# Reordering the drain of the second layer: the last tile's normalised transposes and low split move earlier, the transpose code becomes a shared helper, and one early tap of the first layer moves

A Trainium2 kernel in raw Bass, reviewed for correctness before it was run.

## The reference

~~~python
import numpy as np
import jax
import jax.numpy as jnp
def _softmax(x, axis=-1):
    return jax.nn.softmax(x, axis=axis)
def _gelu(x):
    return jax.nn.gelu(x, approximate=True)
def _silu(x):
    return jax.nn.silu(x)
def _sigmoid(x):
    return jax.nn.sigmoid(x)
def _layernorm(x, axis=-1, eps=1e-05):
    m = jnp.mean(x, axis=axis, keepdims=True)
    v = jnp.var(x, axis=axis, keepdims=True)
    return (x - m) / jnp.sqrt(v + eps)
def _scatter_add(tgt, idx, src, axis=0):
    return tgt.at[idx].add(src)
def _segment_sum(src, seg, n):
    return jax.ops.segment_sum(src, seg, n)
kernel_name = 'mk_conv_seq_d2_conv_nhwc384_r4_8acd6d'
def setup_inputs(seed: int=0):
    np.random.seed(seed)
    _w = jnp.asarray
    def _rec_inputs():
        import jax
        import jax.numpy as jnp
        _gk = jax.random.key(seed)
        x = -0.0002221 + 1 * jax.random.normal(jax.random.fold_in(_gk, 1), (16, 16, 16, 96), jnp.float32)
        return x
    x = _rec_inputs()
    def _L0_conv_setup():
        import jax, jax.numpy as jnp
        import numpy as np
        DECAY = 0.6
        GAIN = 0.4
        def _layernorm(x, g, b, eps=1e-05):
            m = x.mean(-1, keepdims=True)
            v = x.var(-1, keepdims=True)
            return (x - m) * jax.lax.rsqrt(v + eps) * g + b
        def _ema_scan(x, axis, reverse=False):
            a = jnp.full_like(x, DECAY)
            b = GAIN * x
            def comb(c1, c2):
                a1, b1 = c1
                a2, b2 = c2
                return (a1 * a2, a2 * b1 + b2)
            _, y = jax.lax.associative_scan(comb, (a, b), axis=axis, reverse=reverse)
            return y
        key = jax.random.key(seed)
        B, H, W, D = (16, 16, 16, 96)
        inner = 2 * D
        hidden = 4 * D
        ks = jax.random.split(key, 12)
        s = 0.02
        return {'x': jax.random.normal(ks[0], (B, H, W, D), jnp.float32), 'n1_g': jnp.ones((D,), jnp.float32), 'n1_b': jnp.zeros((D,), jnp.float32), 'w_in': s * jax.random.normal(ks[1], (D, inner), jnp.float32), 'b_in': jnp.zeros((inner,), jnp.float32), 'k_conv': s * jax.random.normal(ks[2], (3, 3, 1, inner), jnp.float32), 'on_g': jnp.ones((inner,), jnp.float32), 'on_b': jnp.zeros((inner,), jnp.float32), 'w_out': s * jax.random.normal(ks[3], (inner, D), jnp.float32), 'b_out': jnp.zeros((D,), jnp.float32), 'n2_g': jnp.ones((D,), jnp.float32), 'n2_b': jnp.zeros((D,), jnp.float32), 'w1': s * jax.random.normal(ks[4], (D, hidden), jnp.float32), 'b1': jnp.zeros((hidden,), jnp.float32), 'w2': s * jax.random.normal(ks[5], (hidden, D), jnp.float32), 'b2': jnp.zeros((D,), jnp.float32)}
    _L0_conv_all = _L0_conv_setup()
    _L0_conv_in = {k: v for k, v in _L0_conv_all.items() if k in ('n1_g', 'n1_b', 'w_in', 'b_in', 'k_conv', 'on_g', 'on_b', 'w_out', 'b_out', 'n2_g', 'n2_b', 'w1', 'b1', 'w2', 'b2')}
    del _L0_conv_all
    def _L1_conv_setup():
        import jax, jax.numpy as jnp
        import numpy as np
        B, H, W, C, T = (16, 32, 32, 96, 8)
        HID = int(4.0 * C)
        EPS = 1e-06
        def _ln(x, scale, bias):
            mu = jnp.mean(x, axis=-1, keepdims=True)
            var = jnp.mean(jnp.square(x - mu), axis=-1, keepdims=True)
            return (x - mu) * jax.lax.rsqrt(var + EPS) * scale + bias
        key = jax.random.key(seed)
        ks = jax.random.split(key, 8)
        w = lambda k, shape: jax.random.normal(k, shape, jnp.float32) * 0.02
        return {'x': jax.random.normal(ks[0], (B, H, W, C), jnp.float32), 'norm1_scale': jnp.ones((C,), jnp.float32), 'norm1_bias': jnp.zeros((C,), jnp.float32), 'Wu': w(ks[1], (C, C)), 'bu': jnp.zeros((C,), jnp.float32), 'Wg': w(ks[2], (C, C)), 'bg': jnp.zeros((C,), jnp.float32), 'A': w(ks[3], (C, C)), 'norm2_scale': jnp.ones((C,), jnp.float32), 'norm2_bias': jnp.zeros((C,), jnp.float32), 'mlp_w1': w(ks[4], (C, HID)), 'mlp_b1': jnp.zeros((HID,), jnp.float32), 'mlp_w2': w(ks[5], (HID, C)), 'mlp_b2': jnp.zeros((C,), jnp.float32)}
    _L1_conv_all = _L1_conv_setup()
    _L1_conv_in = {k: v for k, v in _L1_conv_all.items() if k in ('norm1_scale', 'norm1_bias', 'Wu', 'bu', 'Wg', 'bg', 'A', 'norm2_scale', 'norm2_bias', 'mlp_w1', 'mlp_b1', 'mlp_w2', 'mlp_b2')}
    del _L1_conv_all
    return {'x': x, 'L0_conv_n1_g': _L0_conv_in['n1_g'], 'L0_conv_n1_b': _L0_conv_in['n1_b'], 'L0_conv_w_in': _L0_conv_in['w_in'], 'L0_conv_b_in': _L0_conv_in['b_in'], 'L0_conv_k_conv': _L0_conv_in['k_conv'], 'L0_conv_on_g': _L0_conv_in['on_g'], 'L0_conv_on_b': _L0_conv_in['on_b'], 'L0_conv_w_out': _L0_conv_in['w_out'], 'L0_conv_b_out': _L0_conv_in['b_out'], 'L0_conv_n2_g': _L0_conv_in['n2_g'], 'L0_conv_n2_b': _L0_conv_in['n2_b'], 'L0_conv_w1': _L0_conv_in['w1'], 'L0_conv_b1': _L0_conv_in['b1'], 'L0_conv_w2': _L0_conv_in['w2'], 'L0_conv_b2': _L0_conv_in['b2'], 'L1_conv_norm1_scale': _L1_conv_in['norm1_scale'], 'L1_conv_norm1_bias': _L1_conv_in['norm1_bias'], 'L1_conv_Wu': _L1_conv_in['Wu'], 'L1_conv_bu': _L1_conv_in['bu'], 'L1_conv_Wg': _L1_conv_in['Wg'], 'L1_conv_bg': _L1_conv_in['bg'], 'L1_conv_A': _L1_conv_in['A'], 'L1_conv_norm2_scale': _L1_conv_in['norm2_scale'], 'L1_conv_norm2_bias': _L1_conv_in['norm2_bias'], 'L1_conv_mlp_w1': _L1_conv_in['mlp_w1'], 'L1_conv_mlp_b1': _L1_conv_in['mlp_b1'], 'L1_conv_mlp_w2': _L1_conv_in['mlp_w2'], 'L1_conv_mlp_b2': _L1_conv_in['mlp_b2']}
def reference(x, L0_conv_n1_g, L0_conv_n1_b, L0_conv_w_in, L0_conv_b_in, L0_conv_k_conv, L0_conv_on_g, L0_conv_on_b, L0_conv_w_out, L0_conv_b_out, L0_conv_n2_g, L0_conv_n2_b, L0_conv_w1, L0_conv_b1, L0_conv_w2, L0_conv_b2, L1_conv_norm1_scale, L1_conv_norm1_bias, L1_conv_Wu, L1_conv_bu, L1_conv_Wg, L1_conv_bg, L1_conv_A, L1_conv_norm2_scale, L1_conv_norm2_bias, L1_conv_mlp_w1, L1_conv_mlp_b1, L1_conv_mlp_w2, L1_conv_mlp_b2):
    import jax
    import jax.numpy as jnp
    def _L0_conv_ref(x, n1_g, n1_b, w_in, b_in, k_conv, on_g, on_b, w_out, b_out, n2_g, n2_b, w1, b1, w2, b2):
        import jax, jax.numpy as jnp
        import numpy as np
        DECAY = 0.6
        GAIN = 0.4
        def _layernorm(x, g, b, eps=1e-05):
            m = x.mean(-1, keepdims=True)
            v = x.var(-1, keepdims=True)
            return (x - m) * jax.lax.rsqrt(v + eps) * g + b
        def _ema_scan(x, axis, reverse=False):
            a = jnp.full_like(x, DECAY)
            b = GAIN * x
            def comb(c1, c2):
                a1, b1 = c1
                a2, b2 = c2
                return (a1 * a2, a2 * b1 + b2)
            _, y = jax.lax.associative_scan(comb, (a, b), axis=axis, reverse=reverse)
            return y
        inner = w_in.shape[1]
        h = _layernorm(x, n1_g, n1_b)
        p = h @ w_in + b_in
        local = jax.lax.conv_general_dilated(p, k_conv, window_strides=(1, 1), padding='SAME', dimension_numbers=('NHWC', 'HWIO', 'NHWC'), feature_group_count=inner)
        lr = _ema_scan(local, axis=2)
        rl = _ema_scan(local, axis=2, reverse=True)
        tb = _ema_scan(local, axis=1)
        bt = _ema_scan(local, axis=1, reverse=True)
        mixed = 0.25 * (lr + rl + tb + bt) + local
        mixed = _layernorm(mixed, on_g, on_b)
        x = x + (mixed @ w_out + b_out)
        h2 = _layernorm(x, n2_g, n2_b)
        m = jax.nn.gelu(h2 @ w1 + b1, approximate=False) @ w2 + b2
        return x + m
    def _L1_conv_ref(x, norm1_scale, norm1_bias, Wu, bu, Wg, bg, A, norm2_scale, norm2_bias, mlp_w1, mlp_b1, mlp_w2, mlp_b2):
        import jax, jax.numpy as jnp
        import numpy as np
        B, H, W, C, T = (16, 32, 32, 96, 8)
        HID = int(4.0 * C)
        EPS = 1e-06
        def _ln(x, scale, bias):
            mu = jnp.mean(x, axis=-1, keepdims=True)
            var = jnp.mean(jnp.square(x - mu), axis=-1, keepdims=True)
            return (x - mu) * jax.lax.rsqrt(var + EPS) * scale + bias
        xn = _ln(x, norm1_scale, norm1_bias)
        u = jnp.einsum('bhwc,cd->bhwd', xn, Wu) + bu
        g = jax.nn.sigmoid(jnp.einsum('bhwc,cd->bhwd', xn, Wg) + bg)
        def step(h, _):
            h = g * jnp.einsum('bhwc,cd->bhwd', h, A) + (1.0 - g) * u
            return (h, None)
        h_last, _ = jax.lax.scan(step, jnp.zeros_like(u), None, length=T)
        x = x + h_last
        xn2 = _ln(x, norm2_scale, norm2_bias)
        m = jax.nn.gelu(jnp.einsum('bhwc,cf->bhwf', xn2, mlp_w1) + mlp_b1)
        m = jnp.einsum('bhwf,fc->bhwc', m, mlp_w2) + mlp_b2
        return x + m
    def _gn(v, G=32, eps=1e-05):
        B_, H_, W_, C_ = v.shape
        g = v.reshape(B_, H_, W_, G, C_ // G)
        m = jnp.mean(g, axis=(1, 2, 4), keepdims=True)
        s = jnp.var(g, axis=(1, 2, 4), keepdims=True)
        return ((g - m) / jnp.sqrt(s + eps)).reshape(v.shape)
    def _ln_c(v, eps=1e-06):
        m = jnp.mean(v, axis=-1, keepdims=True)
        s = jnp.var(v, axis=-1, keepdims=True)
        return (v - m) / jnp.sqrt(s + eps)
    def _ln_t(v, eps=1e-05):
        m = jnp.mean(v, axis=-1, keepdims=True)
        s = jnp.var(v, axis=-1, keepdims=True)
        return (v - m) / jnp.sqrt(s + eps)
    def _to_tokens(v):
        B_, H_, W_, C_ = v.shape
        return v.reshape(B_, H_ * W_, C_)
    def _from_tokens(t, like):
        return t.reshape(like.shape)
    x = _L0_conv_ref(x, L0_conv_n1_g, L0_conv_n1_b, L0_conv_w_in, L0_conv_b_in, L0_conv_k_conv, L0_conv_on_g, L0_conv_on_b, L0_conv_w_out, L0_conv_b_out, L0_conv_n2_g, L0_conv_n2_b, L0_conv_w1, L0_conv_b1, L0_conv_w2, L0_conv_b2)
    x = _L1_conv_ref(x, L1_conv_norm1_scale, L1_conv_norm1_bias, L1_conv_Wu, L1_conv_bu, L1_conv_Wg, L1_conv_bg, L1_conv_A, L1_conv_norm2_scale, L1_conv_norm2_bias, L1_conv_mlp_w1, L1_conv_mlp_b1, L1_conv_mlp_w2, L1_conv_mlp_b2)
    return x
_drawn_inputs = setup_inputs
def setup_inputs(seed=0):
    import zlib
    import numpy as np
    out = dict(_drawn_inputs(seed))
    spreads = {'L0_conv_n1_g': (1.0, 0.2),
     'L0_conv_n1_b': (0.0, 0.1),
     'L0_conv_b_in': (0.0, 0.1),
     'L0_conv_on_g': (1.0, 0.2),
     'L0_conv_on_b': (0.0, 0.298),
     'L0_conv_b_out': (0.0, 0.1),
     'L0_conv_n2_g': (1.0, 0.6),
     'L0_conv_n2_b': (0.0, 0.8),
     'L0_conv_b1': (0.0, 0.439),
     'L0_conv_b2': (0.0, 0.1),
     'L1_conv_norm1_scale': (1.0, 0.6),
     'L1_conv_norm1_bias': (0.0, 0.8),
     'L1_conv_bu': (0.0, 0.1),
     'L1_conv_bg': (0.0, 0.8),
     'L1_conv_norm2_scale': (1.0, 0.6),
     'L1_conv_norm2_bias': (0.0, 0.8),
     'L1_conv_mlp_b1': (0.0, 0.384),
     'L1_conv_mlp_b2': (0.0, 0.1)}
    factors = {'L1_conv_Wg': 5.197, 'L1_conv_A': 4.928}
    for name, (base, spread) in spreads.items():
        noise = np.random.default_rng([zlib.crc32(name.encode()), seed]).standard_normal(out[name].shape)
        drawn = base * np.exp(spread * noise) if base else spread * noise
        out[name] = jnp.asarray(drawn.astype(out[name].dtype))
    for name, factor in factors.items():
        out[name] = (out[name] * factor).astype(out[name].dtype)
    return out
~~~

## The kernel before

This version passed the check below.

Parts that the change does not touch are left out, as marked.

~~~python
from contextlib import ExitStack
import concourse.bass as bass
from concourse import mybir
F32 = mybir.dt.float32
F32R = mybir.dt.float32r
ALU = mybir.AluOpType
ACT = mybir.ActivationFunctionType
IMAGES, SIDE, D = 16, 16, 96
INNER, HIDDEN, STEPS = 2 * D, 4 * D, 8
DECAY, GAIN = 0.6, 0.4
P = 128
TOKENS = SIDE * SIDE
TILES = IMAGES // 2
TILE = 2 * TOKENS
CHUNKS = TILE // P
HB = INNER - P
HJ = HIDDEN // P
ROW = SIDE + 1
IMG = ROW * ROW
LEAD = ROW + 1
TAPS = [(dy, dx) for dy in (-1, 0, 1) for dx in (-1, 0, 1)]
EPS0, EPS1 = 1e-5, 1e-6
COLS = (["n1_g", "n1_b", "b_inA", "b_inB"] + [f"kA{t}" for t in range(9)] + [f"kB{t}" for t in range(9)]
# ... lines 24 to 28 left out
def tile_known(t):
    return not isinstance(t, int) or 0 <= t < TILES
def is_last(t):
    return isinstance(t, int) and t == TILES - 1
def wait(engine, sem, count):
    if not isinstance(count, int) or count > 0:
        engine.wait_ge(sem, count)
def build(nc, x, cols_d, rows_d, w0_d, w1_d, mix_d, ident_d, out):
    x_d = x.rearrange("(t i p) f -> t p i f", i=2, p=P)
    out_d = out.rearrange("(t i p) f -> t p i f", i=2, p=P)
    with ExitStack() as ctx:
        def sb(name, cols, dt=F32, rows=P):
            return ctx.enter_context(nc.sbuf_tensor(name, [rows, cols], dt))
        def sem(name):
            return ctx.enter_context(nc.semaphore(name))
        bank = [ctx.enter_context(nc.psum_tensor(f"bank{b}", [P, 512], F32)) for b in range(8)]
# ... lines 45 to 60 left out
        B = {n: bias[:, k:k + 1] for k, n in enumerate(
# ... lines 62 to 71 left out
        power, minus, eps0, eps1 = (sb(n, 4) for n in ("power", "minus", "eps0", "eps1"))
        xn1, xn2, xn3, xn4 = (sb(f"xn{k}", CHUNKS * D) for k in (1, 2, 3, 4))
        xc1, xc2, xc3, xc4 = (sb(f"xc{k}", TILE) for k in (1, 2, 3, 4))
        xh1, xh2, xh3, xh4 = (sb(f"xh{k}", TILE, F32R) for k in (1, 2, 3, 4))
        xl1, xl2, xl3, xl4 = (sb(f"xl{k}", TILE, F32R) for k in (1, 2, 3, 4))
        SPAN_A, SPAN_B = LEAD + 2 * IMG + LEAD, LEAD + IMG + LEAD
        pA, pB = sb("pA", SPAN_A), sb("pB", SPAN_B)
# ... lines 79 to 87 left out
        s = {n: sem(n) for n in (
# ... lines 89 to 93 left out
            "hid_psum", "gelu_done", "w2_done", "x3_ready",
            "bn3_step", "mv3_ready", "ln3_step", "xn3_ready", "tr3_done", "x3_split", "x3_lo", "ugv_psum",
            "ugv_ready", "bits_set", "seeded", "step_done", "q_ready", "h8_ready", "trh_done", "x4_ready",
            "bn4_step", "mv4_ready", "ln4_step", "xn4_ready", "x4b_ready", "tr4_done", "x4_split", "x4_lo",
            "hid1_psum", "gelu1_done", "m2_done", "y_ready", "y_stored")}
        block = ctx.enter_context(nc.Block())
        def x_tile(t):
# ... lines 101 to 147 left out
        def _(pool):
# ... lines 149 to 154 left out
            def split_low(lo, v, hi):
                return pool.tensor_tensor(lo[0:D, :], v[0:D, :], hi[0:D, :].bitcast(F32), ALU.subtract)
            def inverse_std(rs, mv, eps, step, done):
                pool.tensor_tensor(rs[:, :], mv[:, 1:8:2], eps[:, :], ALU.add).then_inc(step, 1)
# ... lines 159 to 170 left out
            def body0(i):
# ... lines 172 to 197 left out
                if tile_known(c):
                    pool.wait_ge(s["x_loaded"], 16 * c + 16)
                    if isinstance(i, int) and i == 0:
                        pool.wait_ge(s["prep"], PREP_BROW)
                    wait(pool, s["x2_ready"], 4 * c)
# ... lines 203 to 210 left out
            def ln3_low(f):
                if tile_known(f):
                    pool.wait_ge(s["x3_split"], 2 * f + 2)
                    wait(pool, s["ugv_psum"], 3 * f)
                    split_low(xl3, xc3, xh3).then_inc(s["x3_lo"], 1)
# ... lines 216 to 222 left out
            def body1(i):
                n, f, m = i + 2, i + 1, i - 1
                if tile_known(m):
                    pool.wait_ge(s["mv4_ready"], 4 * m + 4)
                    wait(pool, s["xn4_ready"], 4 * m)
                    inverse_std(rs4, mv4, eps1, s["ln4_step"], 2 * m)
                ln3_std(n)
                ln3_low(f)
                if tile_known(m):
                    wait(pool, s["y_ready"], m)
                    add_row(x4b[:, :], x4[:, :], rows[:, 2 * D:3 * D], s["x4b_ready"])
                if tile_known(m) and not is_last(m):
                    pool.wait_ge(s["x4_split"], 2 * m + 2)
                    wait(pool, s["hid1_psum"], 3 * m)
                    split_low(xl4, xc4, xh4).then_inc(s["x4_lo"], 1)
            run(pool, body0, body1, head)
        @block.scalar
        def _(act):
# ... lines 241 to 252 left out
            def split3(f):
                if tile_known(f):
                    act.wait_ge(s["tr3_done"], f + 1)
                    wait(act, s["x3_lo"], f)
                    wait(act, s["ugv_psum"], 3 * f)
                    split_high(xc3[0:D, :], xh3[0:D, :], bank[T_BANK][0:D, :], s["x3_split"])
            def normalize1(n):
                if not tile_known(n):
                    return
                act.wait_ge(s["ln1_step"], 4 * n + 4)
# ... lines 263 to 268 left out
            def padded_images(f):
                if not tile_known(f):
                    return
                act.wait_ge(s["p_psum"], 2 * f + 2)
                if isinstance(f, int) and f == 0:
                    act.wait_ge(s["pads_zero"], 4)
                    act.wait_ge(s["prep"], PREP_BIAS0)
# ... lines 276 to 287 left out
            def body0(i):
                n, f, m, g = i + 2, i + 1, i - 1, i - 2
                if tile_known(m):
                    for k in range(2):
# ... lines 292 to 294 left out
                        act.activation(local[:, k * 384:(k + 1) * 384], bank[4 + k][:, 0:384],
                                       ACT.Copy).then_inc(s["local_ready"], 1)
                if isinstance(i, int) and i == TILES:
                    split3(0)
                if tile_known(f):
# ... lines 300 to 317 left out
                if tile_known(m):
# ... lines 319 to 321 left out
                    act.activation(mcB[:, :], bank[5][:, 0:TOKENS], ACT.Copy).then_inc(s["mc_ready"], 1)
                first_w_in = isinstance(i, int) and i == -1
                if first_w_in:
                    padded_images(f)
                else:
                    normalize1(n)
                if tile_known(g) and not is_last(g):
                    gelu0(g, (6, 7, 6))
                if not first_w_in:
                    padded_images(f)
                else:
                    normalize1(n)
            def body1(i):
                f, c, m, g = i + 1, i, i - 1, i - 2
                def seed(k):
                    if tile_known(c):
                        if isinstance(i, int) and i == 0 and k < 2:
                            act.wait_ge(s["bits_set"], 2 * k + 2)
                        for h in range(2):
                            if k != 1:
                                wait(act, s["q_ready"], QS * c + (2 * k - 2 + h if k else h - 1))
                            act.activation(rec(k, h), vh[0:D, half(h)], ACT.Copy).then_inc(s["seeded"], 1)
                def gelu(j):
                    if tile_known(g):
                        if j == 0:
                            wait(act, s["m2_done"], g)
                        act.wait_ge(s["hid1_psum"], 3 * g + j + 1)
                        act.activation(hid1[:, j * TILE:(j + 1) * TILE], bank[M1_BANK[j]][:, :],
                                       ACT.Gelu_apprx_tanh, bias=B[f"m1_{j}"]).then_inc(s["gelu1_done"], 1)
# ... lines 351 to 366 left out
                seed(1)
                if isinstance(i, int) and i == 0:
                    seed(2)
                    gelu0(TILES - 1, M1_BANK)
                    act.preload_act_table(ACT.Gelu_apprx_tanh)
                else:
                    gelu(0)
                    gelu(1)
# ... lines 375 to 380 left out
                if tile_known(m):
                    act.wait_ge(s["tr4_done"], m + 1)
                    wait(act, s["x4_lo"], m)
                    wait(act, s["hid1_psum"], 3 * m)
                    split_high(xc4[0:D, :], xh4[0:D, :], bank[T_BANK][0:D, :], s["x4_split"])
                seed(6)
            act.preload_act_table(ACT.Gelu)
            run(act, body0, body1)
        @block.vector
        def _(dve):
# ... lines 391 to 405 left out
            def split_weight(v, hi, lo, width, done):
# ... lines 407 to 409 left out
                return prep(dve.tensor_tensor(lo[0:D, 0:width], v[0:D, 0:width],
                                              hi[0:D, 0:width].bitcast(F32), ALU.subtract))
            def w0s(name, n=P):
                return w0[0:n, W0[name][0]:W0[name][1]]
            def w1s(name, n=P):
                return w1[0:n, W1[name][0]:W1[name][1]]
            def scaled(res, v, factor, scale2=None):
                return prep(dve.tensor_scalar(res, v, factor, scale2, ALU.mult, ALU.bypass if scale2 is None else ALU.mult))
            def setup_w_in():
                dve.wait_ge(s["cols_loaded"], 16)
# ... lines 420 to 449 left out
            def setup1():
                dve.wait_ge(s["w1_loaded"], 16)
                prep(dve.tensor_tensor(a_i[0:D, :], w1s("A", D), ident[0:D, 0:D], ALU.subtract))
                done = scaled(a_half[0:D, :], w1s("A", D), 0.5)
                dve.wait_ge(s["prep_psum"], 4)
# ... lines 455 to 479 left out
            def normalize(xn, v, mv, rs, ready):
                for k in range(CHUNKS):
                    dve.tensor_scalar(xn[:, k * D:(k + 1) * D], v[:, k * D:(k + 1) * D],
                                      mv[:, 2 * k:2 * k + 1], rs[:, k:k + 1],
                                      ALU.subtract, ALU.mult).then_inc(ready, 1)
            def ln3_stats(n, between=lambda h: None):
                dve.wait_ge(s["x3_ready"], n + 1)
                wait(dve, s["ln3_step"], 2 * n)
                wait(dve, s["xn3_ready"], 4 * n)
                xt = x_tile(n)
                stats(st3, mv3, lambda k: xt[:, k * D:(k + 1) * D], s["bn3_step"], s["mv3_ready"], n, between)
            def ln3_normalize(n):
                if tile_known(n):
                    dve.wait_ge(s["ln3_step"], 2 * n + 2)
                    wait(dve, s["tr3_done"], n)
                    normalize(xn3, x_tile(n), mv3, rs3, s["xn3_ready"])
            def head(i):
                if i == TILES - 2:
                    ln3_stats(0)
                if i == TILES - 1:
                    ln3_normalize(0)
                    ln3_stats(1)
                if i == TILES:
                    ln3_normalize(1)
            def body0(i):
                n, c, m, e = i + 2, i, i - 1, i - 3
                def tap(k, groups=(0, 1)):
                    if not tile_known(c):
                        return
                    for grp in groups:
                        acc, src = tap_views(k)[grp]
                        if k == 1:
                            dve.wait_ge(s["tap0_done"], 2 * c + 1 + grp)
                        else:
                            dve.wait_ge(s["conv_step"], 16 * c + 2 * k - 3 + grp)
                        dve.scalar_tensor_tensor(out=acc, in0=src, scalar=col(f"k{'AB'[grp]}{k}"), in1=acc,
                                                 op0=ALU.mult, op1=ALU.add).then_inc(s["conv_step"], 1)
                if isinstance(i, int) and i == -1:
                    setup_w_in()
                if isinstance(i, int) and i == 2:
                    setup2()
                if tile_known(n):
                    dve.wait_ge(s["x_loaded"], 16 * n + 16)
                    wait(dve, s["ln1_step"], 4 * n)
                    xt = x_tile(n)
                    stats(st1, mv1, lambda k: xt[:, k * D:(k + 1) * D], s["bn1_step"], s["mv1_ready"], n,
                          between=lambda grp: tap(1, [grp]))
                else:
                    tap(1)
                if isinstance(i, int) and i == -1:
                    setup0()
                tap(2)
                tap(3)
                if tile_known(e):
                    residual3(e, bank[7])
                if isinstance(i, int) and i == 1:
                    setup1()
                early = 6 if isinstance(i, int) and i == 1 else 4
                for k in range(4, early + 1):
                    tap(k)
                if tile_known(m):
                    dve.wait_ge(s["mixed_ready"], 2 * m + 2)
                    wait(dve, s["lnm_step"], 2 * m)
                    stats(stm, mvm, lambda k: mixed[:, (k % 2) * 384 + (k // 2) * INNER:(k % 2) * 384 + (k // 2 + 1) * INNER],
                          s["bnm_step"], s["mvm_ready"], m, between=lambda grp: tap(early + 1, [grp]))
                else:
                    tap(early + 1)
                for k in range(early + 2, 8):
                    tap(k)
                if tile_known(m):
                    dve.wait_ge(s["xb_ready"], m + 1)
                    dve.wait_ge(s["lnm_step"], 2 * m + 2)
                    wait(dve, s["xn2_ready"], 4 * m)
                    wait(dve, s["x2b_ready"], m)
                    dve.wait_ge(s["wout_done"], m + 1)
                    for k in range(CHUNKS):
                        dve.scalar_tensor_tensor(out=x2[:, k * D:(k + 1) * D], in0=bank[1][:, k * D:(k + 1) * D],
                                                 scalar=rsm[:, k:k + 1], in1=xb[:, k * D:(k + 1) * D],
                                                 op0=ALU.mult, op1=ALU.add).then_inc(s["x2_ready"], 1)
                    wait(dve, s["ln2_step"], 3 * m)
                    dve.wait_ge(s["x2_ready"], 4 * m + 4)
                    stats(st2, mv2, lambda k: x2[:, k * D:(k + 1) * D], s["bn2_step"], s["mv2_ready"], m,
                          between=lambda grp: tap(8, [grp]))
                else:
                    tap(8)
            def body1(i):
                n, c, m, g = i + 2, i, i - 1, i - 2
                def step(k, halves=(0, 1)):
                    if tile_known(c):
                        for h in halves:
                            dve.wait_ge(s["step_done"], 14 * c + 2 * k + h + 1)
                            dve.scalar_tensor_tensor(out=q[0:D, half(h)], in0=th[0:D, half(h)], scalar=1.0,
                                                     in1=rec(k, h), op0=ALU.add, op1=ALU.mult)\
                               .then_inc(s["q_ready"], 1)
                if tile_known(c):
                    dve.wait_ge(s["ugv_ready"], 3 * c + 3)
                    dve.scalar_tensor_tensor(out=q[0:D, :], in0=th[0:D, :], scalar=1.0, in1=nu[0:D, :],
                                             op0=ALU.add, op1=ALU.mult).then_inc(s["q_ready"], 1)
                if tile_known(m):
                    dve.wait_ge(s["trh_done"], m + 1)
                    wait(dve, s["xn4_ready"], 4 * m)
                    wait(dve, s["x4b_ready"], m)
                    dve.tensor_tensor(x4[:, :], bank[T_BANK][:, 0:384], x_tile(m), ALU.add).then_inc(s["x4_ready"], 1)
                    wait(dve, s["ln4_step"], 2 * m)
                    dve.wait_ge(s["x4_ready"], m + 1)
                    stats(st4, mv4, lambda k: x4[:, k * D:(k + 1) * D], s["bn4_step"], s["mv4_ready"], m,
                          between=lambda h: step(0, [h]))
                else:
                    step(0)
                step(1)
                if tile_known(n):
                    ln3_stats(n, between=lambda h: step(2, [h]))
                else:
                    step(2)
                step(3)
                if tile_known(m):
                    dve.wait_ge(s["ln4_step"], 2 * m + 2)
                    wait(dve, s["tr4_done"], m)
                    normalize(xn4, x4, mv4, rs4, s["xn4_ready"])
                step(4)
                if tile_known(g):
                    dve.wait_ge(s["x4b_ready"], g + 1)
                    wait(dve, s["y_stored"], 16 * g)
                    dve.wait_ge(s["m2_done"], g + 1)
                    dve.tensor_tensor(y[:, :], bank[V_BANK][:, 0:384], x4b[:, :], ALU.add).then_inc(s["y_ready"], 1)
                if isinstance(i, int) and i == 0:
                    residual3(TILES - 1, bank[V_BANK])
                step(5)
                ln3_normalize(n)
                step(6)
                if is_last(m):
                    dve.wait_ge(s["x4_split"], 2 * m + 2)
                    dve.wait_ge(s["hid1_psum"], 3 * m)
                    dve.tensor_tensor(xl4[0:D, :], xc4[0:D, :], xh4[0:D, :].bitcast(F32), ALU.subtract)\
                       .then_inc(s["x4_lo"], 1)
                if tile_known(c):
                    wait(dve, s["trh_done"], c)
                    dve.wait_ge(s["q_ready"], QS * c + QS)
                    dve.scalar_tensor_tensor(out=h8[0:D, :], in0=nu[0:D, :], scalar=-2.0, in1=q[0:D, :],
                                             op0=ALU.mult, op1=ALU.add).then_inc(s["h8_ready"], 1)
            run(dve, body0, body1, head)
        @block.tensor
        def _(pe):
            def wc0(name, lo=0, hi=None, n=P):
                a, b = W0[name]
                return w0[0:n, a + lo:b if hi is None else a + hi]
            def wc1(name, lo=0, hi=None, n=P):
                a, b = W1[name]
                return w1[0:n, a + lo:b if hi is None else a + hi]
            def setup_bias():
                pe.wait_ge(s["cols_loaded"], 16)
                pe.wait_ge(s["w0_loaded"], 16)
                pe.matmul(bank[4][:, 0:1], wc0("w_in", 0, 128, D), col("n1_b", D), start=True, stop=True)
                pe.matmul(bank[4][:, 1:2], wc0("w_in", 128, 256, D), col("n1_b", D), start=True, stop=False)
                pe.matmul(bank[4][:, 1:2], wc0("w_in", 256, 384, D), col("n1_b", D), start=False, stop=True)
                pe.wait_ge(s["w0_loaded2"], 16)
                for j in range(HJ):
                    last = pe.matmul(bank[4][:, 2 + j:3 + j], wc0("w1", j * P, (j + 1) * P, D), col("n2_b", D),
                                     start=True, stop=True)
                last.then_inc(s["prep_psum"], 1)
            def setup_w_out():
                pe.wait_ge(s["prep"], PREP_WOUT)
                pe.matmul(bank[5][:, 0:D], onbA[:, :], wc0("w_outA"), start=True, stop=False)
                pe.matmul(bank[5][:, 0:D], onbB[0:HB, :], wc0("w_outB", n=HB), start=False, stop=True)\
                  .then_inc(s["prep_psum"], 1)
                pe.matmul(bank[6][:, 0:D], ones[:, :], woA_f[:, :], start=True, stop=False)
                pe.matmul(bank[6][:, 0:D], ones[0:HB, :], woB_f[0:HB, :], start=False, stop=True)\
                  .then_inc(s["prep_psum"], 1)
            def setup1():
                pe.wait_ge(s["w1_loaded"], 16)
                pe.transpose(bank[7][0:D, 0:D], wc1("Wu", n=D), ident[0:D, 0:D]).then_inc(s["prep_psum"], 1)
                pe.matmul(bank[6][0:D, 0:1], wc1("Wu", n=D), col("c3", D), start=True, stop=True)
                pe.matmul(bank[6][0:D, 1:2], wc1("Wg", n=D), col("c3", D), start=True, stop=True)
                for j in range(HJ):
                    last = pe.matmul(bank[6][:, 2 + j:3 + j], wc1("m1", j * P, (j + 1) * P, D), col("c4", D),
                                     start=True, stop=True)
                last.then_inc(s["prep_psum"], 1)
            def setup2():
                pe.wait_ge(s["prep"], PREP_BU)
                pe.matmul(bank[7][0:D, P:P + D], wuT[0:D, :], a_i[0:D, :], start=True, stop=True)
                pe.matmul(bank[7][0:D, 2 * P:2 * P + 1], a_i[0:D, :], B["u"][0:D], start=True, stop=True)\
                  .then_inc(s["prep_psum"], 1)
            def transposes(dst, src, done):
                for k in range(CHUNKS):
                    last = pe.transpose(dst[0:D, k * P:(k + 1) * P], src[:, k * D:(k + 1) * D], ident[:, :])
                last.then_inc(done, 1)
            def three_passes(dst, wh, wl, xh, xl, first=True, last=True):
                pe.matmul(dst, wh, xh, start=first, stop=False)
                pe.matmul(dst, wh, xl, start=False, stop=False)
# ... lines 669 to 686 left out
            def ln3_transposes(f):
                pe.wait_ge(s["xn3_ready"], 4 * f + 4)
                wait(pe, s["x4_ready"], f - 1)
                transposes(bank[T_BANK], xn3, s["tr3_done"])
            def ugv(f, k):
                if k == 0:
                    pe.wait_ge(s["x3_lo"], f + 1)
                    pe.wait_ge(s["x3_split"], 2 * f + 2)
                    if isinstance(f, int) and f == 0:
                        pe.wait_ge(s["p_ready"], 2 * TILES)
                        pe.wait_ge(s["gelu_done"], 3 * TILES - 3)
                    elif isinstance(f, int) and f == 1:
                        pe.wait_ge(s["x3_ready"], TILES)
                    else:
                        wait(pe, s["y_ready"], f - 2)
                w = slice((2, 1, 0)[k] * D, ((2, 1, 0)[k] + 1) * D)
                three_passes(bank[(V_BANK, G_BANK, U_BANK)[k]][0:D, :], w3_h[0:D, w], w3_l[0:D, w],
                             xh3[0:D, :], xl3[0:D, :]).then_inc(s["ugv_psum"], 1)
            def body0(i):
                f, m, g, e = i + 1, i - 1, i - 2, i - 3
                if isinstance(i, int) and i == 1:
                    pe.wait_ge(s["prep"], PREP_WOC)
                if tile_known(e):
                    mlp2(e, 0, bank[7])
                if tile_known(m):
                    wait(pe, s["mc_ready"], 2 * m)
                    for grp, parts in enumerate((((0, cA, 0), (2, cA, 2 * P + SIDE)), ((1, cB, 0),))):
# ... lines 714 to 718 left out
                        last.then_inc(s["cT_done"], 1)
                if isinstance(i, int) and i == -1:
                    setup_bias()
                if tile_known(f):
                    pe.wait_ge(s["xn1_ready"], 4 * f + 4)
                    wait(pe, s["x1_split"], 2 * f)
                    if isinstance(i, int) and i == -1:
                        pe.wait_ge(s["ident_loaded"], 16)
                    transposes(bank[0], xn1, s["trx_done"])
                if isinstance(i, int) and i == -1:
                    setup_w_out()
                if isinstance(i, int) and i == 1:
                    setup1()
                if tile_known(e):
                    mlp2(e, 1, bank[7])
                    mlp2(e, 2, bank[7])
                if isinstance(i, int) and i == TILES:
                    ln3_transposes(0)
                if isinstance(i, int) and i == TILES + 1:
                    for k in range(3):
                        ugv(0, k)
                if tile_known(m):
                    pe.wait_ge(s["local_ready"], 2 * m + 2)
                    if isinstance(i, int) and i == 1:
                        pe.wait_ge(s["mix_loaded"], 16)
                    for a in range(2):
# ... lines 745 to 748 left out
                        last.then_inc(s["mix_done"], 1)
                if isinstance(i, int) and i == 1:
                    setup2()
                if tile_known(g):
# ... lines 753 to 757 left out
                    for im in range(2):
                        for a in range(2):
                            src = mixed[:, a * 384 + 2 * P * im:a * 384 + 2 * P * im + P]
                            k = 2 * im + a
                            pe.transpose(bank[4][:, k * P:(k + 1) * P], src, ident[:, :])
                    for a in range(2):
                        last = pe.transpose(bank[5][:, a * P:(a + 1) * P], mixed[:, a * 384 + P:a * 384 + 2 * P],
                                            ident[:, :])
                    last.then_inc(s["mtr_done"], 1)
                if tile_known(f):
                    pe.wait_ge(s["x1_lo"], f + 1)
                    pe.wait_ge(s["x1_split"], 2 * f + 2)
                    if isinstance(i, int) and i == -1:
                        pe.wait_ge(s["prep"], PREP_WIN)
                    wait(pe, s["p_ready"], 2 * f)
                    three_passes(bank[2][:, :], wi_h[0:D, 0:P], wi_l[0:D, 0:P], xh1[0:D, :], xl1[0:D, :])\
                        .then_inc(s["p_psum"], 1)
                    for im in range(2):
                        w = slice(P * (im + 1), P * (im + 2))
                        x_ = slice(TOKENS * im, TOKENS * (im + 1))
                        last = three_passes(bank[3][:, 0:TOKENS], wi_h[0:D, w], wi_l[0:D, w], xh1[0:D, x_],
                                            xl1[0:D, x_], first=(im == 0), last=(im == 1))
                    last.then_inc(s["p_psum"], 1)
                if tile_known(m):
                    pe.wait_ge(s["mc_ready"], 2 * m + 2)
                    wait(pe, s["x2_split"], 2 * m)
                    for k in range(CHUNKS):
                        im, a = k // 2, k % 2
                        pe.matmul(bank[1][:, k * D:(k + 1) * D], mcA[:, k * P:(k + 1) * P], woA[:, :],
                                  start=True, stop=False)
                        last = pe.matmul(bank[1][:, k * D:(k + 1) * D], mcB[:, a * P:(a + 1) * P],
                                         (woB0, woB1)[im][:, :], start=False, stop=True)
                    last.then_inc(s["wout_done"], 1)
                if tile_known(g) and not is_last(g):
                    if isinstance(i, int) and i == 2:
                        pe.wait_ge(s["prep"], PREP_ALL)
                    mlp1(g, 0, bank[6])
                    wait(pe, s["x3_ready"], g)
                    mlp1(g, 1, bank[7])
                    pe.wait_ge(s["gelu_done"], 3 * g + 1)
                    mlp1(g, 2, bank[6])
            def head(i):
                if i != TILES + 1:
                    return
                for k in range(2):
                    for h in range(2):
                        if k == 0:
                            pe.wait_ge(s["mc_ready"], 2 * TILES)
                        elif h == 0:
                            pe.wait_ge(s["x3_ready"], TILES - 1)
                        else:
                            pe.wait_ge(s["x2_split"], 2 * TILES)
                        pe.matmul(rec(k, h), a_half[0:D, :], xc1[0:D, half(h)], start=True, stop=True)\
                          .then_inc(s["bits_set"], 1)
            def body1(i):
                f, c, m, g = i + 1, i, i - 1, i - 2
                def step(k):
                    if tile_known(c):
                        for h in range(2):
                            pe.wait_ge(s["seeded"], 14 * c + 2 * k + h + 1)
                            pe.wait_ge(s["q_ready"], QS * c + max(2 * k + h, 1))
                            pe.matmul(rec(k, h), a_half[0:D, :], q[0:D, half(h)], start=False, stop=True,
                                      skip_group_check=True).then_inc(s["step_done"], 1)
                def m1(j):
                    if isinstance(i, int) and i == 0:
                        pe.wait_ge(s["ugv_ready"], j + 1)
                        mlp1(TILES - 1, j, bank[M1_BANK[j]])
                    if tile_known(g):
                        if j == 0:
                            pe.wait_ge(s["x4_lo"], g + 1)
                            pe.wait_ge(s["x4_split"], 2 * g + 2)
                        if tile_known(c):
                            pe.wait_ge(s["ugv_ready"], 3 * c + j + 1)
                        elif j == 0:
                            pe.wait_ge(s["y_ready"], g)
                        w = slice(P * j, P * (j + 1))
                        three_passes(bank[M1_BANK[j]][:, :], m1_h[0:D, w], m1_l[0:D, w], xh4[0:D, :], xl4[0:D, :])\
                            .then_inc(s["hid1_psum"], 1)
                def m2(j):
                    if isinstance(i, int) and i == 0:
                        mlp2(TILES - 1, j, bank[V_BANK])
                    if tile_known(g):
                        pe.wait_ge(s["gelu1_done"], 3 * g + j + 1)
                        for k in range(CHUNKS):
                            last = pe.matmul(bank[V_BANK][:, k * D:(k + 1) * D],
                                             hid1[:, j * TILE + k * P:j * TILE + (k + 1) * P],
                                             wc1("m2", j * D, (j + 1) * D), start=(j == 0 and k == 0),
                                             stop=(j == HJ - 1), skip_group_check=True)
                        if j == HJ - 1:
                            last.then_inc(s["m2_done"], 1)
                if tile_known(m):
                    pe.wait_ge(s["h8_ready"], m + 1)
                    wait(pe, s["x4_split"], 2 * m)
                    for k in range(CHUNKS):
                        last = pe.transpose(bank[T_BANK][:, k * D:(k + 1) * D], h8[0:D, k * P:(k + 1) * P],
                                            ident[0:D, 0:D])
                    last.then_inc(s["trh_done"], 1)
                m1(0)
                m1(1)
                step(0)
                m1(2)
                step(1)
                if tile_known(f):
                    ln3_transposes(f)
                m2(0)
                step(2)
                m2(1)
                step(3)
                m2(2)
                step(4)
                if tile_known(m):
                    pe.wait_ge(s["xn4_ready"], 4 * m + 4)
                    pe.wait_ge(s["x4_ready"], m + 1)
                    if tile_known(f):
                        pe.wait_ge(s["x3_split"], 2 * f + 2)
                    transposes(bank[T_BANK], xn4, s["tr4_done"])
                step(5)
                if tile_known(f):
                    ugv(f, 0)
                step(6)
                if tile_known(f):
                    ugv(f, 1)
                    ugv(f, 2)
            run(pe, body0, body1, head)
QS = 2 * STEPS - 1
T_BANK = 0
V_BANK, G_BANK, U_BANK = M1_BANK = 2, 3, 6
REC_BANK = (4, 7, 5, 1)
PREP_WIN = 3
PREP_WOUT = 7
PREP_BIAS0 = 12
PREP_BROW = 13
PREP_WOC = 16
PREP_W1 = 19
PREP_WUT = 22
PREP_BU = 23
PREP_BG = 24
PREP_ALL = 37
VECTORS = {
    "n1_g": "L0_conv_n1_g", "n1_b": "L0_conv_n1_b", "n2_g": "L0_conv_n2_g", "n2_b": "L0_conv_n2_b",
    "s3": "L1_conv_norm1_scale", "c3": "L1_conv_norm1_bias", "bu": "L1_conv_bu", "bg": "L1_conv_bg",
    "s4": "L1_conv_norm2_scale", "c4": "L1_conv_norm2_bias"}
def kernel(**inputs):
    import numpy as np
    import concourse.bacc as bacc
    from concourse.bass_utils import run_bass_kernel_spmd
    a = {k: np.asarray(v) for k, v in inputs.items()}
    cols = np.zeros((P, len(COLS)), np.float32)
    def put(name, v):
        cols[:len(v), COLS.index(name)] = v
    def put_inner(name, v):
        k = {"k": lambda g: name.replace("?", g)}["k"]
        put(k("A"), v[:P])
        put(k("B"), np.concatenate([v[P:], v[P:]]))
    for name, source in VECTORS.items():
        put(name, a[source])
    put_inner("b_in?", a["L0_conv_b_in"])
    put_inner("on_g?", a["L0_conv_on_g"])
    put_inner("on_b?", a["L0_conv_on_b"])
    taps = a["L0_conv_k_conv"].reshape(9, INNER)
    for t in range(9):
        put_inner(f"k?{t}", taps[t])
    for j in range(HJ):
        put(f"b1_{j}", a["L0_conv_b1"][j * P:(j + 1) * P])
        put(f"m1_{j}", a["L1_conv_mlp_b1"][j * P:(j + 1) * P])
    rows = np.concatenate([a["L0_conv_b_out"], a["L0_conv_b2"], a["L1_conv_mlp_b2"]])[None, :]
    w0 = np.zeros((P, 1248), np.float32)
    w0[:D, 0:P] = a["L0_conv_w_in"][:, :P]
    w0[:D, P:P + HB] = a["L0_conv_w_in"][:, P:]
    w0[:D, 2 * P + HB:3 * P] = a["L0_conv_w_in"][:, P:]
# ... lines 928 to 945 left out
    args = [nc.dram_tensor(f"in_{n}", v.shape, F32, kind="ExternalInput").ap() for n, v in arrays.items()]
    out = nc.dram_tensor("out", (IMAGES * P, 2 * D), F32, kind="ExternalOutput").ap()
# ... lines 948 to 951 left out
~~~

## The change

The change shortens the tail of the second layer, where the recurrence has no more steps to hide the last tile's work. The tensor engine transposes the last tile's normalised `x4` before the previous tile's second MLP matmuls, and the vector engine forms `xl4` before it adds that tile's output. A helper, `ln4_transposes`, serves both the usual position and the early one. In the first layer, the trip that also runs `setup1` now does one convolution tap fewer ahead of the mixed statistics.

~~~diff
--- before.py
+++ after.py
@@ -533,9 +533,9 @@
                 if tile_known(e):
                     residual3(e, bank[7])
                 if isinstance(i, int) and i == 1:
                     setup1()
-                early = 6 if isinstance(i, int) and i == 1 else 4
+                early = 5 if isinstance(i, int) and i == 1 else 4
                 for k in range(4, early + 1):
                     tap(k)
                 if tile_known(m):
                     dve.wait_ge(s["mixed_ready"], 2 * m + 2)
@@ -596,8 +596,13 @@
                     dve.wait_ge(s["ln4_step"], 2 * m + 2)
                     wait(dve, s["tr4_done"], m)
                     normalize(xn4, x4, mv4, rs4, s["xn4_ready"])
                 step(4)
+                if is_last(m):
+                    dve.wait_ge(s["x4_split"], 2 * m + 2)
+                    dve.wait_ge(s["hid1_psum"], 3 * m)
+                    dve.tensor_tensor(xl4[0:D, :], xc4[0:D, :], xh4[0:D, :].bitcast(F32), ALU.subtract)\
+                       .then_inc(s["x4_lo"], 1)
                 if tile_known(g):
                     dve.wait_ge(s["x4b_ready"], g + 1)
                     wait(dve, s["y_stored"], 16 * g)
                     dve.wait_ge(s["m2_done"], g + 1)
@@ -606,13 +611,8 @@
                     residual3(TILES - 1, bank[V_BANK])
                 step(5)
                 ln3_normalize(n)
                 step(6)
-                if is_last(m):
-                    dve.wait_ge(s["x4_split"], 2 * m + 2)
-                    dve.wait_ge(s["hid1_psum"], 3 * m)
-                    dve.tensor_tensor(xl4[0:D, :], xc4[0:D, :], xh4[0:D, :].bitcast(F32), ALU.subtract)\
-                       .then_inc(s["x4_lo"], 1)
                 if tile_known(c):
                     wait(dve, s["trh_done"], c)
                     dve.wait_ge(s["q_ready"], QS * c + QS)
                     dve.scalar_tensor_tensor(out=h8[0:D, :], in0=nu[0:D, :], scalar=-2.0, in1=q[0:D, :],
@@ -808,8 +808,14 @@
                         else:
                             pe.wait_ge(s["x2_split"], 2 * TILES)
                         pe.matmul(rec(k, h), a_half[0:D, :], xc1[0:D, half(h)], start=True, stop=True)\
                           .then_inc(s["bits_set"], 1)
+            def ln4_transposes(m):
+                pe.wait_ge(s["xn4_ready"], 4 * m + 4)
+                pe.wait_ge(s["x4_ready"], m + 1)
+                if not is_last(m):
+                    pe.wait_ge(s["x3_split"], 2 * m + 6)
+                transposes(bank[T_BANK], xn4, s["tr4_done"])
             def body1(i):
                 f, c, m, g = i + 1, i, i - 1, i - 2
                 def step(k):
                     if tile_known(c):
@@ -858,20 +864,18 @@
                 m1(2)
                 step(1)
                 if tile_known(f):
                     ln3_transposes(f)
+                if is_last(m):
+                    ln4_transposes(m)
                 m2(0)
                 step(2)
                 m2(1)
                 step(3)
                 m2(2)
                 step(4)
-                if tile_known(m):
-                    pe.wait_ge(s["xn4_ready"], 4 * m + 4)
-                    pe.wait_ge(s["x4_ready"], m + 1)
-                    if tile_known(f):
-                        pe.wait_ge(s["x3_split"], 2 * f + 2)
-                    transposes(bank[T_BANK], xn4, s["tr4_done"])
+                if tile_known(m) and not is_last(m):
+                    ln4_transposes(m)
                 step(5)
                 if tile_known(f):
                     ugv(f, 0)
                 step(6)
~~~

## The check

The check is the build for the chip, then a run in the instruction-level simulator with its race detector on. The run must end, and the outputs must be finite and agree with the reference within bounds. The ways it can end:

A. it passes
B. a data race: two accesses to the same memory (SBUF, PSUM or DRAM) that nothing orders, a PSUM bank conflict among them
C. a semaphore race: a wait that different increments can meet, or an increment or clear that is not ordered with a wait and can change what the wait sees
D. deadlock or hang: instructions wait on each other for ever, whether the build finds the cycle, the simulator stops, or the run times out
E. NaN or inf turns up in an output or on the way
F. wrong values: finite, but they differ from the reference by more than the check allows
G. a read of memory that was never written or still holds another tile's data, or an access out of bounds
H. the build refuses the kernel: no space, an operand or instruction that the hardware rules do not allow, or a check of the builder such as low-precision accumulation
I. the chip stops the program with an error

## The review, before the run

The constants are `TILES = 8`, `f = i + 1`, `c = i`, `m = i - 1` and `g = i - 2`. `is_last(m)` holds at i = 8.

**Vector engine, `early = 5` at i = 1.** The taps still run in the order 4, 5, 6, 7, 8. Tap 6 goes inside `stats(stm, ...)` and `range(7, 8)` issues tap 7. The `conv_step` targets depend on c, k and grp, not on `early`, so every count is unchanged. Safe.

**`xl4` for the last tile, i = 8.**
- The vector engine waits for `x4_split` >= 16, which needs ScalarE's split, which needs `tr4_done` >= 8.
- The transposes that raise `tr4_done` now precede `m2(0)`. They need only `xn4_ready` >= 32 and `x4_ready` >= 8, both raised by the vector engine earlier in the same trip.
- Pool waits for `y_ready` >= 7 only after its `inverse_std`, so moving `y` for tile 6 behind the split closes no cycle.
- The old `xl4` is read by tile 6's `m1` matmuls, and `hid1_psum` >= 21 covers them. Safe.

**Bank 0 at i = 8.** The `h8` transposes write it and the vector engine reads it into `x4`. `pe.wait_ge(s["x4_ready"], m + 1)` orders the new write after that read. No `ln3_transposes` runs, because f = 9. Bank 2, used by `m1(0)` and `m2`, is not touched by the moved code. Safe.

**The helper's `x3_split` wait.** This place deserves the least trust. The old code had `if tile_known(f): pe.wait_ge(s["x3_split"], 2 * f + 2)`. The new code has `if not is_last(m): pe.wait_ge(s["x3_split"], 2 * m + 6)`. With f = m + 2 the counts are equal, but the guards are not.

| i | m | f | old wait | new wait |
|---|---|---|---|---|
| 1 | 0 | 2 | 6 | 6 |
| 6 | 5 | 7 | 16 | 16 |
| 7 | 6 | 8 | none | **18** |
| 8 | 7 | 9 | none | none |

At i = 7 tile 8 does not exist, so the old guard skipped the wait. `is_last(6)` is false, so the new guard keeps it.

The supply is fixed. `split3(f)` runs only under `tile_known(f)`, for tiles 0 to 7. The targets `2 * f + 2` in `ln3_low` and `ugv` show two increments per tile, so `x3_split` ends at 16. No other visible line raises it, and 18 is out of reach.

The body of `run` is left out, so i = 7 could in principle lie inside a loop with a symbolic index. In that case `tile_known(f)` would have been true in the old version too, and it would have waited for the same 18. That version passed, so i = 7 must be a literal trip there.

The tensor engine therefore stops before tile 6's transposes:
- `tr4_done` stays at 6, and ScalarE's split of tile 6 waits for 7.
- Pool waits for `x4_split` >= 14.
- The vector engine waits in `step(5)` for a `step_done` that the stopped tensor engine would have to raise.

This is the unsatisfiable semaphore wait that the Trainium skill's "Debugging Trainium Hangs" page lists first among kernel-level causes.

**Earlier failures.** For m from 0 to 5 the helper issues the same waits as before, at the same position. Nothing else in the tensor engine's stream changes before i = 7, and the tap move is ordered by the same semaphores. No race, bad read or numerical change comes first. Shapes, dtypes and operands are unchanged, so the build has nothing new to refuse.

Chances: A 2%, B 1%, C 1%, D 94%, E 0.5%, F 0.5%, G 0.5%, H 0.3%, I 0.2%.

Forecast: D

## The result

The version deadlocked.

~~~text
DeadlockException: Deadlock detected!
simulate(): machine quiescent with 17 timeline(s) still parked — deadlock:
  core 0 I-1136: parked on SemWait { wait: SyncWait { sync_type: semaphore, id: 168, ant_name: Some("tr4_done"), wait_mode: sem_ge_imm, wait_value: Some(7), wait_reg: None }, receive_overhead_ns: 4 }
  core 0 I-2212: parked on SemWait { wait: SyncWait { sync_type: semaphore, id: 158, ant_name: Some("step_done"), wait_mode: sem_ge_imm, wait_value: Some(109), wait_reg: None }, receive_overhead_ns: 7 }
  core 0 I-2214: parked on DeviceAcquire { device: Engine { engine: DVE, component: WAIT_STAGE }, role: OTHER, parts: DeviceParts { mask: 65535, mode: 0 } }
  core 0 I-2216: parked on DeviceAcquire { device: Engine { engine: DVE, component: WAIT_STAGE }, role: OTHER, parts: DeviceParts { mask: 65535, mode: 0 } }
  core 0 I-2218: parked on DeviceAcquire { device: Engine { engine: DVE, component: WAIT_STAGE }, role: OTHER, parts: DeviceParts { mask: 65535, mode: 0 } }
  core 0 I-2220: parked on DeviceAcquire { device: Engine { engine: DVE, component: WAIT_STAGE }, role: OTHER, parts: DeviceParts { mask: 65535, mode: 0 } }
  core 0 I-3374: parked on DeviceAcquire { device: Engine { engine: PE, component: WAIT_STAGE }, role: OTHER, parts: DeviceParts { mask: 65535, mode: 0 } }
  core 0 I-3374: parked on SemWait { wait: SyncWait { sync_type: semaphore, id: 152, ant_name: Some("x3_split"), wait_mode: sem_ge_imm, wait_value: Some(18), wait_reg: None }, receive_overhead_ns: 29 }
  core 0 I-3375: parked on DeviceAcquire { device: Engine { engine: PE, component: WAIT_STAGE }, role: OTHER, parts: DeviceParts { mask: 65535, mode: 0 } }
  core 0 I-3376: parked on DeviceAcquire { device: Engine { engine: PE, component: WAIT_STAGE }, role: OTHER, parts: DeviceParts { mask: 65535, mode: 0 } }
  core 0 I-3377: parked on DeviceAcquire { device: Engine { engine: PE, component: WAIT_STAGE }, role: OTHER, parts: DeviceParts { mask: 65535, mode: 0 } }
  core 0 I-3379: parked on DeviceAcquire { device: Engine { engine: PE, component: WAIT_STAGE }, role: OTHER, parts: DeviceParts { mask: 65535, mode: 0 } }
  core 0 I-3473: parked on SemWait { wait: SyncWait { sync_type: semaphore, id: 174, ant_name: Some("y_ready"), wait_mode: sem_ge_reg, wait_value: None, wait_reg: Some("SP_tmp_76") }, receive_overhead_ns: 0 }
  core 0 I-470: parked on SemWait { wait: SyncWait { sync_type: semaphore, id: 169, ant_name: Some("x4_split"), wait_mode: sem_ge_imm, wait_value: Some(14), wait_reg: None }, receive_overhead_ns: 8 }
[cut]
~~~

## The repair

A later version passed the same check. Against the failing version:

~~~diff
--- before.py
+++ after.py
@@ -528,19 +528,19 @@
                     tap(1)
                 if isinstance(i, int) and i == -1:
                     setup0()
                 tap(2)
                 tap(3)
                 if tile_known(e):
                     residual3(e, bank[7])
                 if isinstance(i, int) and i == 1:
                     setup1()
-                early = 5 if isinstance(i, int) and i == 1 else 4
+                early = 4 if isinstance(i, int) and i == 1 else 4
                 for k in range(4, early + 1):
                     tap(k)
                 if tile_known(m):
                     dve.wait_ge(s["mixed_ready"], 2 * m + 2)
                     wait(dve, s["lnm_step"], 2 * m)
                     stats(stm, mvm, lambda k: mixed[:, (k % 2) * 384 + (k // 2) * INNER:(k % 2) * 384 + (k // 2 + 1) * INNER],
                           s["bnm_step"], s["mvm_ready"], m, between=lambda grp: tap(early + 1, [grp]))
                 else:
                     tap(early + 1)
@@ -806,20 +806,20 @@
                         elif h == 0:
                             pe.wait_ge(s["x3_ready"], TILES - 1)
                         else:
                             pe.wait_ge(s["x2_split"], 2 * TILES)
                         pe.matmul(rec(k, h), a_half[0:D, :], xc1[0:D, half(h)], start=True, stop=True)\
                           .then_inc(s["bits_set"], 1)
             def ln4_transposes(m):
                 pe.wait_ge(s["xn4_ready"], 4 * m + 4)
                 pe.wait_ge(s["x4_ready"], m + 1)
-                if not is_last(m):
-                    pe.wait_ge(s["x3_split"], 2 * m + 6)
+                if tile_known(m + 2):
+                    pe.wait_ge(s["x3_split"], 2 * (m + 2) + 2)
                 transposes(bank[T_BANK], xn4, s["tr4_done"])
             def body1(i):
                 f, c, m, g = i + 1, i, i - 1, i - 2
                 def step(k):
                     if tile_known(c):
                         for h in range(2):
                             pe.wait_ge(s["seeded"], 14 * c + 2 * k + h + 1)
                             pe.wait_ge(s["q_ready"], QS * c + max(2 * k + h, 1))
                             pe.matmul(rec(k, h), a_half[0:D, :], q[0:D, half(h)], start=False, stop=True,
~~~

## Which parts matter

Each of these was run through the same check:

- only the part of the repair at lines 537 to 537 (from `early = 5 if isinstance(i, int) and i == 1 else 4`) of the failing version: deadlocked, as before
- only the part of the repair at lines 815 to 816 (from `if not is_last(m):`) of the failing version: passed the check

## Why

The fault is the guard in the new helper `ln4_transposes`. The old code had `if tile_known(f):` before `pe.wait_ge(s["x3_split"], 2 * f + 2)`. The failing version has `if not is_last(m):` before `pe.wait_ge(s["x3_split"], 2 * m + 6)`.

In `body1`, f = i + 1 and m = i - 1, so f = m + 2 and the two counts are equal. The two conditions differ in one trip. At i = 7, m is 6 and f is 8. Tile 8 does not exist, because `TILES` is 8, so the old guard skipped the wait. `is_last(6)` is false, so the new guard keeps it, with 2 * 6 + 6 = 18.

ScalarE's `split3(f)` hands `x3_split` to `split_high`, and only under `tile_known(f)`, so for tiles 0 to 7. The waits for `2 * f + 2` show two increments per tile, which gives 16 in all.

The tool's report fits this in code order:

- On the tensor engine in trip 7, `step(4)` comes before `ln4_transposes(6)`, and `step(5)` comes after it. I-3374 is parked on `x3_split` at 18, so neither the transposes nor `step(5)` are reached.
- ScalarE waits for `tr4_done` at m + 1 before it splits tile m. I-1136 is parked on 7, which is m = 6. Only the transposes behind the stopped wait raise it.
- Pool waits for `x4_split` at 2 * m + 2. I-470 is parked on 14, again m = 6, and that semaphore is raised by the split ScalarE has not started.
- The vector engine's step waits for `14 * c + 2 * k + h + 1`. I-2212 is parked on 109, which is 98 + 10 + 0 + 1: c = 7, k = 5, h = 0. The tensor engine raises that value in `step(5)`, which is behind the stopped wait.

The root is not a ring of engines waiting on each other. One wait asks for more increments than the kernel ever makes, and the other engines stand behind it.

The runs of the parts decide which lines matter. The repair at lines 815 to 816 alone passed. It restores the old condition as `if tile_known(m + 2):` and writes the count as `2 * (m + 2) + 2`, which equals 2 * m + 6. So the guard removes the fault, not the number.

This is a cure. The wait protects `bank[T_BANK]`: ScalarE must finish reading tile f's `xn3` transposes before the tensor engine overwrites the bank. For m = 6 there is no `ln3_transposes(8)`, because that call is also under `tile_known(f)`. So in that trip there is no such read to wait for, and the kept `x4_ready` wait still covers the read of the `h8` transposes.

The change of `early` from 5 to 4 has nothing to do with it. Alone it still deadlocked, and the version with 5 passed once the guard was restored. The earlier transposes for the last tile and the earlier `xl4` split remain in the passing version, so they are not at fault either.

The evidence leaves some points open. The bodies of `run` and `split_high` are left out, so two increments per tile is inferred from the waits. The tool does not print the value at which `x3_split` stopped. The list of 17 timelines is cut. The value of the `y_ready` wait at I-3473 sits in a register and is not shown.

## On a chip

The fault would hang a chip as well, because the wait for 18 on `x3_split` cannot be met by increments that the kernel never issues. This rests on the code's counts and on the Trainium skill's "Debugging Trainium Hangs", which names unsatisfiable semaphore waits as a cause of hangs and describes the execution timeout that follows; no chip run is shown.

## The review in hindsight

The review was right in letter and in cause. The deciding step was the table that set the old and new `x3_split` waits side by side for i = 1, 6, 7 and 8. It showed "none" turning into 18 at i = 7. Matching that against the supply of 16 from `split3` closed the case.

The review also dealt with the left-out `run`: had i = 7 been a symbolic trip, the version before would have waited for 18 too, and it passed. The consequences it listed, `tr4_done` short of 7, Pool on `x4_split` at 14 and the vector engine in `step(5)`, all appear in the report. It could have counted the last one to 109, but nothing it said there was wrong. It judged the move of the tap and the moved `xl4` block safe, and the run of lines 815 to 816 alone, which kept both, passed.

## What to carry to other kernels

When a wait moves into a helper and its guard is rewritten in another variable, tabulate the old and new guard for every trip at both ends of the loop, even if the count itself translates exactly. A guard that asks whether the tile being waited for exists is not the same as one that asks whether the current tile is the last, when the two are more than one tile apart. For each semaphore, compare the largest value any wait can ask for with the total that its producers add to it.
